# A change to a kernel

A Trainium2 kernel in raw Bass. Each change is traced through the code before it is run; then its result is given, and at the end why.

## The inputs

From the reference program:

~~~python
kernel_name = 'mk_lm_tower_d2_tok_ids4096_r4_b8214f'
~~~

The reference program's inputs, by name, type and shape:

~~~text
x: int32 [2, 1024]
L0_tok_dim_embedding: float32 [50257, 8]
L0_tok_compatibility: float32 [8, 8]
L0_attn_Wq: float32 [1024, 1024]
L0_attn_Wk: float32 [1024, 256]
L0_attn_Wv: float32 [1024, 256]
L0_attn_Wo: float32 [1024, 1024]
L0_ffn_W_base: float32 [1024, 1024]
L0_ffn_b_base: float32 [1024]
L0_ffn_W_router: float32 [8, 1024]
L0_ffn_A: float32 [8, 16, 1024]
L0_ffn_B: float32 [8, 1024, 16]
L1_attn_Wq: float32 [1024, 1024]
L1_attn_Wk: float32 [256, 1024]
L1_attn_Wv: float32 [256, 1024]
L1_attn_Wo: float32 [1024, 1024]
L1_ffn_A: float32 [8, 16, 1024]
L1_ffn_B: float32 [8, 1024, 16]
L1_ffn_Wr: float32 [8, 1024]
L1_ffn_br: float32 [8]
~~~

## The kernel

This version passes the check below. Parts that the changes do not touch are left out, as marked.

~~~python
from contextlib import ExitStack
from itertools import count
import concourse.bass as bass
from concourse import mybir
ALU = mybir.AluOpType
ACT = mybir.ActivationFunctionType
AX_X = mybir.AxisListType.X
F32 = mybir.dt.float32
BF16 = mybir.dt.bfloat16
I32 = mybir.dt.int32
U32 = mybir.dt.uint32
ds = bass.ds
P = 128
B = 2
T = 1024
D = 1024
NT = B * T // P
TT = T // P
KD = D // P
H = 32
# ... lines 21 to 24 left out
QK = (H + HKV) * DH
QKV = QK + HKV * DH
NQK = QK // P
SPLITS = 3
# ... lines 29 to 32 left out
NE = 8
R = 16
ER = NE * R
# ... lines 36 to 38 left out
KEEP = 128
AIM = KEEP - 3.5
# ... lines 41 to 43 left out
NS = 2 * (TT - 1)
PASSES = 5
# ... lines 46 to 55 left out
def inv_sqrt(nc, dve, x, x_half, tmp, y):
    nc.vector.tensor_scalar(y.bitcast(I32), x.bitcast(I32), -0.5, float(0x5F3759DF), ALU.mult, ALU.add)
    dve.drain()
    for _ in range(3):
        nc.vector.tensor_tensor(tmp, y, y, ALU.mult)
        dve.drain()
        nc.vector.tensor_tensor(tmp, tmp, x_half, ALU.mult)
        dve.drain()
        nc.vector.scalar_tensor_tensor(out=y, in0=tmp, scalar=1.5, in1=y, op0=ALU.add, op1=ALU.mult)
        dve.drain()
def layer_norm(nc, dve, x, stats, mv, rstd, out):
# ... lines 67 to 71 left out
    v, v_half, tmp, y = (rstd[:, k:k + 1] for k in range(4))
# ... lines 73 to 75 left out
    inv_sqrt(nc, dve, v, v_half, tmp, y)
    return nc.vector.tensor_scalar(out, x, mv[:, 0:1], y, ALU.subtract, ALU.mult)
def token_map(nc, ids, embedding, compat, const, h_dram):
    with ExitStack() as ctx:
        sb = lambda n, s, d=F32: ctx.enter_context(nc.sbuf_tensor(n, s, d))
        ps = lambda n, s: ctx.enter_context(nc.psum_tensor(n, s, F32))
        sem = lambda n: ctx.enter_context(nc.semaphore(n))
# ... lines 83 to 98 left out
        with nc.Block() as block:
            @block.gpsimd
            def _(pool):
# ... lines 102 to 109 left out
            def _(sp):
# ... lines 111 to 118 left out
            def _(dve):
# ... lines 120 to 122 left out
                nc.vector.tensor_tensor(prob[:, :, :], rows[:, :, :], top[:, :].unsqueeze(2).to_broadcast([P, NT, C]),
                                        ALU.subtract).then_inc(shifted, 1)
# ... lines 125 to 140 left out
            def _(pe):
# ... lines 142 to 161 left out
            def _(act):
# ... lines 163 to 170 left out
NUMBERS = count()
def wait_alone(eng, sem, value, met, met_value):
    if isinstance(value, int):
        eng.wait_ge(sem, value)
        return
    with eng.register(f"target_{next(NUMBERS)}") as target:
        eng.reg_mov(target, value)
        eng.wait_ge(met, met_value)
        eng.wait_ge(sem, target)
def project(nc, tag, w_in, use, w_dram, const, h_dram, qk_dram, v_dram):
    with ExitStack() as ctx:
        sb = lambda n, s, d=F32: ctx.enter_context(nc.sbuf_tensor(tag + n, s, d))
        ps = lambda n, s: ctx.enter_context(nc.psum_tensor(tag + n, s, F32))
        sem = lambda n: ctx.enter_context(nc.semaphore(tag + n))
# ... lines 185 to 193 left out
        part = sb("part", [P, 2, SPLITS * QK], BF16)
# ... lines 195 to 211 left out
        with nc.Block() as block:
            @block.sync
            def _(sp):
# ... lines 215 to 245 left out
            def _(pe):
                def row_transposes(j, par):
                    pe.wait_ge(hn_ready, j + 1)
                    if not (isinstance(j, int) and j == 0):
# ... lines 250 to 253 left out
                def qkv(j, par, n):
                    if n == 0:
                        pe.wait_ge(hT_ready, j + 1)
                    if not (isinstance(j, int) and j == 0):
# ... lines 258 to 260 left out
                    for k in range(KD):
                        if isinstance(j, int) and j == 0 and n == 0:
# ... lines 263 to 266 left out
                def qk_transposes(j, par):
                    pe.wait_ge(parts_ready, j + 1)
                    if not (isinstance(j, int) and j == 0):
                        pe.wait_ge(qkT_ready, j * NQ)
                    for t, (a, n) in enumerate(TURNS):
                        if t >= 3:
                            pe.wait_ge(qkT_ready, j * NQ + (t - 2))
                        for c in range(0, n, P):
                            m = nc.tensor.transpose(ps_qk[:, t % 3, c:c + P], part[:, par, a + c:a + c + P],
                                                    ident_b[:, :])
                        m.then_inc(qkT_done, 1)
                def step(j, par, first, last):
                    qkv(j, par, 0)
                    if not first:
# ... lines 281 to 291 left out
            def _(act):
                def row_evac(j, par):
                    act.wait_ge(hT_done, j + 1)
                    if not (isinstance(j, int) and j < 2):
# ... lines 296 to 303 left out
                def step(j, par, first, last):
                    if not first:
                        if not (isinstance(j, int) and j < 3):
# ... lines 307 to 323 left out
            def _(pool):
                def step(j, par, first, last):
                    x = rot[:, par, :]
                    hi, mid, lo = (part[:, par, k * QK:(k + 1) * QK] for k in range(SPLITS))
                    if not (isinstance(j, int) and j < 2):
# ... lines 329 to 332 left out
                    nc.gpsimd.tensor_tensor(x, x, hi, ALU.subtract)
# ... lines 334 to 336 left out
                    nc.gpsimd.tensor_tensor(lo, x, mid, ALU.subtract).then_inc(parts_ready, 1)
# ... lines 338 to 345 left out
            def _(dve):
                def norm(j, par):
                    if isinstance(j, int):
# ... lines 349 to 351 left out
                    if not (isinstance(j, int) and j < 2):
# ... lines 353 to 355 left out
                def rotate(j, par, n):
# ... lines 357 to 359 left out
                    if n == 0 and not (isinstance(j, int) and j < 2):
# ... lines 361 to 373 left out
                def step(j, par, first, last):
# ... lines 375 to 378 left out
                    if not (isinstance(j, int) and j < 2):
# ... lines 380 to 391 left out
def load_queries_keys(sp, gi, q, k, qk_dram, arrived, wait=None):
# ... lines 393 to 402 left out
def load_values(sp, gi, v, v_dram, arrived, wait=None):
# ... lines 404 to 413 left out
def attention(nc, const, qk_dram, v_dram, o_dram):
    GROUPS = B * HKV
    STEPS = 2 * G * TT
    CHUNKS = [c for i in range(TT) for c in [(i, a) for a, _ in chunks((i + 1) * P)]]
    NC = len(CHUNKS)
    with ExitStack() as ctx:
        sb = lambda n, s, d=F32: ctx.enter_context(nc.sbuf_tensor("a0_" + n, s, d))
        ps = lambda n, s: ctx.enter_context(nc.psum_tensor("a0_" + n, s, F32))
        sem = lambda n: ctx.enter_context(nc.semaphore("a0_" + n))
# ... lines 423 to 434 left out
        probT_act, probT_dve, pv_done, o_ready = sem("probT_act"), sem("probT_dve"), sem("pv_done"), sem("o_ready")
        o_out = [sem("o_out0"), sem("o_out1")]
        LOADED = 16 * 17
        def steps():
# ... lines 439 to 446 left out
        PLAN = list(steps())
        IC = 2 * G * NC
        with nc.Block() as block:
            @block.sync
            def _(sp):
# ... lines 452 to 456 left out
                def store(gi, x, it):
                    store_outputs(sp, gi, o[:, x, :, :], o_dram, o_out[x],
                                  lambda: wait_alone(sp, o_ready, it * 2 * G + (x + 1) * G, const_in, 32))
# ... lines 460 to 470 left out
            def _(pe):
                pe.wait_ge(const_ready, 1)
                with pe.Fori(0, GROUPS // 2) as it:
# ... lines 474 to 491 left out
                    def turn(s, unit, i, mine):
                        pe.wait_ge(exp_done, it * STEPS + (s + 1))
                        for n, a, w in mine:
                            if n >= 2:
                                evacuated(n - 2)
                            for c in range(0, w, P):
                                mm = nc.tensor.transpose(ps_t[:, n % 2, c:c + P], prob[:, s % 2, a + c:a + c + P],
                                                         ident[:, :])
                            mm.then_inc(t_done, 1)
                    def values(s, unit, i, mine):
                        if unit >= 2 and i == 0:
                            pe.wait_ge(o_ready, it * (2 * G) + (unit - 1))
                        for n, a, w in mine:
                            evacuated(n)
                        x = unit // G
                        for b in range(i + 1):
                            mm = nc.tensor.matmul(ps_o[:, unit % 2, i * DH:(i + 1) * DH], probT[:, s % 2, b * P:(b + 1) * P],
                                                  v[:, x, b * DH:(b + 1) * DH], start=(b == 0), stop=(b == i))
                        mm.then_inc(pv_done, 1)
                    scores(*PLAN[0])
                    scores(*PLAN[1])
                    for s in range(STEPS):
                        turn(*PLAN[s])
                        if s + 2 < STEPS:
                            scores(*PLAN[s + 2])
                        if s >= 1:
                            values(*PLAN[s - 1])
                    values(*PLAN[STEPS - 1])
            @block.scalar
            def _(act):
                with act.Fori(0, GROUPS // 2) as it:
                    def exps(s, unit, i, mine):
                        act.wait_ge(shift_ready, it * STEPS + (s + 1))
                        if s >= 2:
                            act.wait_ge(t_done, it * IC + PLAN[s - 2][3][-1][0] + 1)
                        w = (i + 1) * P
                        nc.scalar.activation(prob[:, s % 2, 0:w], ps_s[:, s % 2, 0:w], ACT.Exp, scale=SCALE,
                                             bias=shift[:, s % 16:s % 16 + 1],
                                             accum_out=total[:, unit % 2, i:i + 1]).then_inc(exp_done, 1)
# ... lines 531 to 537 left out
                    exps(*PLAN[0])
                    for s in range(STEPS):
                        if s + 1 < STEPS:
                            exps(*PLAN[s + 1])
                        evac(*PLAN[s])
            @block.vector
            def _(dve):
# ... lines 545 to 547 left out
                with dve.Fori(0, GROUPS // 2) as it:
# ... lines 549 to 563 left out
                    def normalise(unit):
                        x, m = unit // G, unit % G
                        dve.wait_ge(pv_done, it * STEPS + (unit + 1) * TT)
                        nc.vector.reciprocal(inv[:, unit % 2, :], total[:, unit % 2, :])
                        dve.drain()
                        nc.vector.tensor_tensor(o[:, x, :, m * DH:(m + 1) * DH], ps_o[:, unit % 2, 0:TT * DH].rearrange("p (i c) -> p i c", c=DH),
                                                inv[:, unit % 2, :].unsqueeze(2).to_broadcast([P, TT, DH]),
                                                ALU.mult).then_inc(o_ready, 1)
                    maxima(*PLAN[0])
                    for s in range(STEPS):
# ... lines 574 to 576 left out
                        if s % TT == 2 and s > TT:
                            normalise(s // TT - 1)
                    normalise(2 * G - 1)
def kept_attention(nc, const, qk_dram, v_dram, o_dram):
    PAIRS = B * H // 2
    PPG = G // 2
    TILES = [(m, i) for m in range(2) for i in range(TT)]
    RANKED = [(m, i) for m, i in TILES if i]
    CH = [(n, m, i, a, w) for n, (m, i, a, w) in enumerate(
        (m, i, a, w) for m, i in TILES for a, w in chunks((i + 1) * P))]
    NC = len(CH)
    with ExitStack() as ctx:
        sb = lambda n, s, d=F32: ctx.enter_context(nc.sbuf_tensor("a1_" + n, s, d))
        ps = lambda n, s: ctx.enter_context(nc.psum_tensor("a1_" + n, s, F32))
        sem = lambda n: ctx.enter_context(nc.semaphore("a1_" + n))
        ident, bias_f = sb("ident", [P, P]), sb("bias_f", [P, P])
        ident_b, bias_b = sb("ident_b", [P, P], BF16), sb("bias_b", [P, P], BF16)
        table = sb("table", [P, 4, NS])
        iota = sb("iota", [P, 8])
        q, k, v = sb("q", [P, 2, G, T], BF16), sb("k", [P, 2, T], BF16), sb("v", [P, TT * DH])
        x = sb("x", [P, 2, 2 * SEG])
        prob = sb("prob", [P, 2, 2 * SEG])
        probT = sb("probT", [P, 2, T])
        o = sb("o", [P, TT, G * DH])
        sign = sb("sign", [P, SEG], BF16)
        above = sb("above", [P, 2, T], BF16)
        below = sb("below", [P, 2, T])
        top, shift = sb("top", [P, 2, 2 * TT]), sb("shift", [P, 2, 2 * TT])
# ... lines 605 to 613 stand in the diff
        rank, nine = sb("rank", [P, NS]), sb("nine", [P, NS, 9])
        hot, pick = sb("hot", [P, NS, 8]), sb("pick", [P, NS, 8])
        limit, follow = sb("limit", [P, NS]), sb("follow", [P, NS])
        fail, failT = sb("fail", [P, 32]), sb("failT", [P, 32])
        fail2, fail2T, flag, any_flag = sb("fail2", [P, 32]), sb("fail2T", [P, 32]), sb("flag", [P, 32], I32), sb("any", [P, 1], I32)
        best, floor = sb("best", [P, 8]), sb("floor", [P, 1])
        ps_s, ps_t, ps_o = ps("ps_s", [P, 2, 2 * BANK]), ps("ps_t", [P, 3, BANK]), ps("ps_o", [P, 2 * TT, DH])
        const_in, const_ready = sem("const_in"), sem("const_ready")
        qk_in, v_in, o_out = sem("qk_in"), sem("v_in"), sem("o_out")
        s_done, x_ready = sem("s_done"), sem("x_ready")
        t_ready, signs_done = sem("t_ready"), sem("signs_done")
        exp_done, prob_ready = sem("exp_done"), sem("prob_ready")
        turn_done, probT_ready, pv_done, o_ready = sem("turn_done"), sem("probT_ready"), sem("pv_done"), sem("o_ready")
        def ps_seg(m, i):
            return m * SEG + off(i)
        def stages(s):
            return dict(score=s + 1 < PAIRS, search=0 <= s < PAIRS, keep=0 <= s - 1 < PAIRS, value=0 <= s - 2 < PAIRS)
        ALL = dict(score=True, search=True, keep=True, value=True)
        FIRST_LOOP, LOOPS = 4, (PAIRS - 6) // 2
        def over_slots(eng, slot):
# ... lines 634 to 638 left out
            for s in range(FIRST_LOOP + 2 * LOOPS, PAIRS + 2):
                slot(s, s % 2, stages(s))
        def share(seq, part, parts):
            return seq[len(seq) * part // parts:len(seq) * (part + 1) // parts]
        with nc.Block() as block:
            @block.sync
            def _(sp):
                sp.dma_start(ident[:, :], const["ident"]).then_inc(const_in, 16)
                sp.dma_start(bias_f[:, :], const["causal"]).then_inc(const_in, 16)
                sp.dma_start(table[:, :, :], const["search"].rearrange("p (a n) -> p a n", a=4)).then_inc(const_in, 16)
# ... lines 649 to 654 left out
                def group(g, ahead, more):
                    if ahead:
                        load_next(g + 1)
                    store_outputs(sp, g, o[:, :, :], o_dram, o_out,
                                  lambda: wait_alone(sp, o_ready, g * PPG + PPG, const_in, 64))
# ... lines 660 to 668 left out
            def _(pe):
                pe.wait_ge(const_ready, 1)
                def slot(s, par, st):
                    def scores(n):
                        m, i = TILES[n]
                        if n == 0 and (1 - par) == 0:
                            pe.wait_ge(qk_in, (s + 1) * 128 + 256)
                        if not (isinstance(s, int) and s < 0 and n < 2):
# ... lines 677 to 685 left out
                    def turn(n, m, i, a, w):
                        if not (isinstance(s, int) and s == 2 and n < 3):
                            pe.wait_ge(probT_ready, (s - 2) * NC + (n - 2))
                        for c in range(0, w, P):
                            at = ps_seg(m, i) + a + c
                            mm = nc.tensor.transpose(ps_t[:, n % 3, c:c + P], prob[:, par, at:at + P], ident[:, :])
                        mm.then_inc(turn_done, 1)
                    def values(n):
                        m, i = TILES[n]
                        last = [c for c in CH if c[1:3] == (m, i)][-1][0]
                        pe.wait_ge(probT_ready, (s - 2) * NC + (last + 1))
                        for b in range(i + 1):
# ... lines 698 to 731 stand in the diff
                        at, w = ps_seg(m, i), (i + 1) * P
                        if i:
                            ins = nc.scalar.activation(prob[:, y, at:at + w], x[:, y, at:at + w], ACT.Exp, scale=SCALE,
                                                       bias=shift[:, y, n:n + 1])
                        else:
                            ins = nc.scalar.activation(prob[:, y, at:at + w], x[:, y, at:at + w], ACT.Exp, scale=SCALE,
                                                       bias=shift[:, y, n:n + 1], accum_out=total[:, y, n:n + 1])
                        ins.then_inc(exp_done, 1)
                    def evac(n, m, i, a, w):
                        act.wait_ge(turn_done, (s - 2) * NC + (n + 1))
                        tile = TILES.index((m, i))
# ... lines 743 to 762 stand in the diff
                dve.wait_ge(const_in, 64)
                nc.vector.tensor_copy(ident_b[:, :], ident[:, :])
                nc.vector.tensor_copy(bias_b[:, :], bias_f[:, :]).then_inc(const_ready, 1)
                nc.vector.memset(state[:, :, :, :], AIM)
                nc.vector.memset(fail[:, :], 0.0)
                nc.vector.memset(fail2[:, :], 0.0)
                nc.vector.memset(floor[:, :], MASKED)
                dve.drain()
                quantile, per_count, keys, half_cols = (table[:, k_, :] for k_ in range(4))
                def slot(s, par, st):
                    y = 1 - par
                    t, count = state[:, par, 0, :], state[:, par, 2, :]
                    def start(z):
                        t0 = state[:, z, 0, :]
                        dve.drain()
                        for n, (m, i) in enumerate(RANKED):
                            at = ps_seg(m, i)
                            step = 1 if i == 1 else 2 if i < 4 else 4
                            nc.vector.bn_stats(stats[:, n, :], x[:, z, at:at + i * P:step])
                        nc.vector.tensor_scalar(shift[:, z, :], top[:, z, :], -SCALE, None, ALU.mult)
                        dve.drain()
                        for n in range(NS):
                            nc.vector.bn_aggr(mv[:, n, :], stats[:, n, :])
                        dve.drain()
                        nc.vector.tensor_scalar(var[:, :], mv[:, :, 1], 1e-20, None, ALU.add)
                        nc.vector.tensor_scalar(var_h[:, :], mv[:, :, 1], 1e-20, -0.5, ALU.add, ALU.mult)
                        dve.drain()
                        inv_sqrt(nc, dve, var[:, :], var_h[:, :], tmp[:, :], rs[:, :])
# ... lines 791 to 819 stand in the diff
                        nc.vector.tensor_scalar(open_[:, :], tmp[:, :], 3.6 ** 2, None, ALU.is_gt)
                        if p == 0:
                            nc.vector.scalar_tensor_tensor(out=new[:, :], in0=count, scalar=-AIM, in1=dev[:, :],
                                                           op0=ALU.add, op1=ALU.mult)
# ... lines 824 to 843 stand in the diff
                            ins.then_inc(t_ready, 1)
                    def rank_steps(n):
                        m, i = RANKED[n]
                        at, w, r = ps_seg(m, i), (i + 1) * P, n % 2
                        tl = state[:, y, 0, n:n + 1]
                        return (
                            lambda: nc.vector.tensor_scalar(above[:, r, 0:w], x[:, y, at:at + w], tl, None, ALU.is_ge,
                                                            ALU.add, accum_out=exact[:, n:n + 1]),
                            lambda: nc.vector.scalar_tensor_tensor(out=below[:, r, 0:w], in0=above[:, r, 0:w],
                                                                   scalar=MASKED, in1=x[:, y, at:at + w], op0=ALU.mult,
                                                                   op1=ALU.add),
                            lambda: nc.vector.max(nine[:, n, 1:9], below[:, r, 0:w]),
                        )
                    def rank_some(part, parts):
                        mine = share(list(range(NS)), part, parts)
                        todo = [rank_steps(n) for n in mine]
                        for c in range(len(mine) + 2):
                            for d in (2, 1, 0):
                                if 0 <= c - d < len(mine):
                                    todo[c - d][d]()
                            dve.drain()
                    def choose():
                        tl = state[:, y, 0, :]
                        nc.vector.tensor_scalar(rank[:, :], exact[:, :], -1.0, float(KEEP), ALU.mult, ALU.add)
                        nc.vector.tensor_copy(nine[:, :, 0], tl)
                        dve.drain()
                        nc.vector.tensor_tensor(hot[:, :, :], iota[:, :].unsqueeze(1).to_broadcast([P, NS, 8]),
                                                rank[:, :].unsqueeze(2).to_broadcast([P, NS, 8]), ALU.is_equal)
                        dve.drain()
                        nc.vector.tensor_tensor(pick[:, :, :], hot[:, :, :], nine[:, :, 0:8], ALU.mult)
                        dve.drain()
                        nc.vector.tensor_reduce(limit[:, :], pick[:, :, :], AX_X, ALU.add)
                        nc.vector.tensor_tensor(hot[:, :, :], hot[:, :, :], nine[:, :, 1:9], ALU.mult)
                        dve.drain()
                        nc.vector.tensor_reduce(follow[:, :], hot[:, :, :], AX_X, ALU.add)
                        dve.drain()
                        nc.vector.tensor_tensor(fail[:, 0:NS], follow[:, :], limit[:, :], ALU.is_ge)
                        dve.drain()
                        nc.vector.transpose(failT[:, :], fail[:, :])
                        dve.drain()
                        nc.vector.tensor_reduce(fail2[:, 0:1], failT[:, :], AX_X, ALU.max)
                        dve.drain()
                        nc.vector.transpose(fail2T[:, :], fail2[:, :])
                        dve.drain()
                        nc.vector.tensor_copy(flag[:, :], fail2T[:, :])
                        nc.vector.tensor_reduce(any_flag[:, :], fail2T[:, :], AX_X, ALU.max)
                        dve.drain()
# ... lines 891 to 897 left out
                    def select_exactly(n):
# ... lines 899 to 912 left out
                        nc.vector.copy_predicated(x[:, y, at:at + w], lost, floor[:, :].to_broadcast([P, w]))
                        dve.drain()
                    def keep(n):
                        m, i = TILES[n]
                        if i == 0:
                            return
                        r = RANKED.index((m, i))
                        at, w = ps_seg(m, i), (i + 1) * P
                        dve.wait_ge(exp_done, (s - 1) * (2 * TT) + (n + 1))
                        nc.vector.scalar_tensor_tensor(out=prob[:, y, at:at + w], in0=x[:, y, at:at + w],
                                                       scalar=limit[:, r:r + 1], in1=prob[:, y, at:at + w],
                                                       op0=ALU.is_ge, op1=ALU.mult,
                                                       accum_out=total[:, y, n:n + 1]).then_inc(prob_ready, 1)
                    def fetch(n):
                        m, i = TILES[n]
                        at, w = ps_seg(m, i), (i + 1) * P
# ... lines 929 to 936 stand in the diff
                                if st["keep"] and n == 1:
                                    dve.drain()
                                fetch(n - 1)
                            if st["keep"]:
                                dve.drain()
                    def normalise():
                        dve.wait_ge(pv_done, (s - 2) * (2 * TT) + 2 * TT)
                        nc.vector.reciprocal(inv[:, :], total[:, par, :])
                        dve.drain()
                        for m in range(2):
                            c = (2 * par + m) * DH
                            ins = nc.vector.tensor_tensor(
                                o[:, :, c:c + DH], ps_o[:, m * TT:(m + 1) * TT, :],
                                inv[:, m * TT:(m + 1) * TT].unsqueeze(2).to_broadcast([P, TT, DH]), ALU.mult)
                        ins.then_inc(o_ready, 1)
                    def exact_where_needed():
                        with dve.If_ne(raised(any_flag), 0):
                            wait_alone(dve, exp_done, (s - 1) * (2 * TT) + 2 * TT, const_in, 64)
                            for n in range(NS):
                                with dve.If_ne(raised(flag[:, n:n + 1]), 0):
                                    select_exactly(n)
# ... lines 958 to 986 stand in the diff
    top2 = base_dram is not None
    AR = ER + NE
    with ExitStack() as ctx:
        sb = lambda n, s, d=F32: ctx.enter_context(nc.sbuf_tensor(tag + n, s, d))
        ps = lambda n, s: ctx.enter_context(nc.psum_tensor(tag + n, s, F32))
        sem = lambda n: ctx.enter_context(nc.semaphore(tag + n))
        ident = sb("ident", [P, P])
        iota = sb("iota", [P, NE])
        wo = sb("wo", [P, KD, D])
        base = sb("base", [P, KD, D]) if top2 else None
        ar = sb("ar", [P, KD, AR])
        bT = sb("bT", [P, D])
        bias = sb("bias", [P, D if top2 else NE])
# ... lines 1000 to 1002 left out
        low, lowT = sb("low", [P, ER]), sb("lowT", [P, P])
# ... lines 1004 to 1008 left out
        part = sb("part", [P, 2])
# ... lines 1010 to 1019 left out
        with nc.Block() as block:
            @block.sync
            def _(sp):
# ... lines 1023 to 1029 left out
                sp.dma_start(bias[:, :], bias_dram.partition_broadcast(P)).then_inc(rest_in, 16)
# ... lines 1031 to 1052 left out
            def _(pe):
                def out_transposes(j, par):
                    pe.wait_ge(o_in[par], (j - par) * 8 + 16)
                    if not (isinstance(j, int) and j == 0):
# ... lines 1057 to 1060 left out
                def out_project(j, par):
                    pe.wait_ge(oT_ready, j + 1)
                    if not (isinstance(j, int) and j == 0):
                        pe.wait_ge(added, j)
                    for a, n in chunks(D):
                        for k in range(KD):
                            if isinstance(j, int) and j == 0 and a == 0:
# ... lines 1068 to 1077 left out
                def down(j, par):
                    pe.wait_ge(hT_ready, j + 1)
                    if not (isinstance(j, int) and j == 0):
# ... lines 1081 to 1085 left out
                def dense(j, par):
                    if not (isinstance(j, int) and j == 0):
# ... lines 1088 to 1092 left out
                def up(j, par):
                    pe.wait_ge(low_ready, j + 1)
                    nc.tensor.transpose(ps_l[:, 0:P], low[:, :], ident[:, :]).then_inc(lowT_done, 1)
                    if not top2 and not (isinstance(j, int) and j == 0):
# ... lines 1097 to 1102 left out
                def step(j, par, first, last):
# ... lines 1104 to 1107 left out
                    if top2:
                        if first:
# ... lines 1110 to 1121 left out
            def _(act):
# ... lines 1123 to 1127 left out
                def out_evac(j):
                    if not (isinstance(j, int) and j == 0):
                        act.wait_ge(wo_done, j)
                    evac(j, oT_done, oT, oT_ready)
                def row_evac(j):
                    if not (isinstance(j, int) and j == 0):
                        act.wait_ge(lowT_done, j)
                    evac(j, hT_done, hT, hT_ready)
                def step(j, par, first, last):
                    act.wait_ge(neg_ready, j + 1)
                    nc.scalar.activation(expd[:, :], logit[:, :], ACT.Exp, bias=neg[:, :],
                                         accum_out=total[:, :]).then_inc(exp_done, 1)
# ... lines 1140 to 1142 left out
                    if not first:
# ... lines 1144 to 1151 left out
            def _(dve):
                def residual(j, par):
# ... lines 1154 to 1157 left out
                    if not (isinstance(j, int) and j == 0):
                        dve.wait_ge(hT_done, j)
                    layer_norm(nc, dve, h[:, par, :], stats[:, :], mv[:, :], rstd[:, :], hn[:, :]).then_inc(hn_ready, 1)
                def route(j, par):
# ... lines 1162 to 1164 left out
                    else:
                        nc.vector.tensor_tensor(logit[:, :], ps_a[:, ER:AR], bias[:, 0:NE], ALU.add)
# ... lines 1167 to 1171 left out
                    if top2:
# ... lines 1173 to 1182 left out
                        nc.vector.tensor_scalar(part[:, :], best[:, 0:2], inv[:, :], LORA, ALU.mult, ALU.mult)
                        dve.drain()
                        nc.vector.tensor_scalar(one[:, :], iota[:, :], at_f[:, 0:1], part[:, 0:1], ALU.is_equal,
                                                ALU.mult)
                        nc.vector.tensor_scalar(mix[:, :], iota[:, :], at_f[:, 1:2], part[:, 1:2], ALU.is_equal,
# ... lines 1188 to 1195 left out
                    if not (isinstance(j, int) and j == 0):
                        dve.wait_ge(lowT_done, j)
                    nc.vector.tensor_tensor(low[:, :].rearrange("p (e r) -> p e r", r=R),
# ... lines 1199 to 1201 left out
                def finish(j, par):
                    if not (isinstance(j, int) and j < 2):
                        dve.wait_ge(y_out[par], (j - par) * 8)
                    if top2:
                        nc.vector.tensor_tensor(h[:, par, :], h[:, par, :], bias[:, :], ALU.add)
# ... lines 1207 to 1209 left out
                def step(j, par, first, last):
                    route(j, par)
                    if not last:
                        residual(j + 1, 1 - par)
                    finish(j, par)
                dve.wait_ge(rest_in, 16 * ab_loads)
                residual(0, 0)
                step(0, 0, True, False)
                step(1, 1, False, False)
                with dve.Fori(0, (NT - 4) // 2) as r:
                    for c in (2, 3):
                        step(r * 2 + c, c % 2, False, False)
                step(NT - 2, 0, False, False)
# ... lines 1223 to 1229 stand in the diff
    rope = np.concatenate([cos, cos, -sin, sin], axis=1).astype(np.float32)
    rope = rope.reshape(TT, P, 2 * DH).transpose(1, 0, 2).reshape(P, TT * 2 * DH)
    causal = np.where(np.arange(P)[None, :] > np.arange(P)[:, None], MASKED, 0.0).astype(np.float32)
    row = np.arange(P)[:, None]
# ... lines 1234 to 1241 stand in the diff
    iota = np.broadcast_to(np.arange(16, dtype=np.float32), (P, 16))
    return {"ident": np.eye(P, dtype=np.float32), "rope": np.ascontiguousarray(rope), "causal": causal,
            "search": np.ascontiguousarray(search), "iota": np.ascontiguousarray(iota)}
def build(nc, t, out, const, layers=9):
    dram = lambda n, s, d=F32: nc.dram_tensor(n, s, d, kind="Internal").ap()
    h0, h1 = dram("h0", (B * T, D)), dram("h1", (B * T, D))
    qk0, v0, o0 = dram("qk0", (SPLITS * QK, B * T), BF16), dram("v0", (P, HKV * NT * DH)), dram("o0", (B * T, D))
    qk1, v1, o1 = dram("qk1", (SPLITS * QK, B * T), BF16), dram("v1", (P, HKV * NT * DH)), dram("o1", (B * T, D))
    with ExitStack() as ctx:
        w_in = [ctx.enter_context(nc.semaphore(f"w_in{k}")) for k in range(KD)]
        token_map(nc, t["ids"], t["embedding"], t["compat"], const, h0)
# ... lines 1253 to 1261 left out
def dump(nc, h, out):
    with nc.sbuf_tensor("dump", [P, NT * D], F32) as x, nc.semaphore("dump_a") as a, nc.Block() as block:
        @block.sync
        def _(sp):
# ... lines 1266 to 1270 left out
def kernel(**inputs):
    import numpy as np
    import concourse.bacc as bacc
    from concourse.bass_utils import run_bass_kernel_spmd as run
    x = {k: np.asarray(v) for k, v in inputs.items()}
    arrays = {
# ... lines 1277 to 1279 left out
        "wqkv0": np.concatenate([x["L0_attn_Wq"], x["L0_attn_Wk"], x["L0_attn_Wv"]], axis=1),
        "wo0": x["L0_attn_Wo"],
        "ar0": np.concatenate([x["L0_ffn_A"].reshape(ER, D), x["L0_ffn_W_router"]], axis=0).T,
# ... lines 1283 to 1285 left out
        "wqkv1": np.concatenate([x["L1_attn_Wq"], x["L1_attn_Wk"], x["L1_attn_Wv"]], axis=0).T,
        "wo1": x["L1_attn_Wo"].T,
        "ar1": np.concatenate([x["L1_ffn_A"].reshape(ER, D), x["L1_ffn_Wr"]], axis=0).T,
# ... lines 1289 to 1294 left out
    for group, aps in ((arrays, taps), (consts, tabs)):
        for name, a in group.items():
            a = np.ascontiguousarray(a)
            feed[f"in_{name}"] = a
            aps[name] = nc.dram_tensor(f"in_{name}", a.shape, mybir.dt.from_np(a.dtype), kind="ExternalInput").ap()
# ... lines 1300 to 1303 left out
~~~

## The check

Each version is built for the chip and then run in the instruction-level simulator with its race detector on. The run must end, and the outputs must be finite and agree with the reference within bounds. A version can fail by a data race, a semaphore race, a deadlock, NaN or inf, wrong values, a read of memory that it has not written, or a refusal by the build. The simulator fills memory that was never written with NaN and refuses most reads of bytes that still belong to an earlier tile.

## Change 1, to the kernel above

~~~diff
--- before.py
+++ after.py
@@ -605,9 +605,9 @@
         total, inv = sb("total", [P, 2, 2 * TT]), sb("inv", [P, 2 * TT])
         stats, mv = sb("stats", [P, NS, 6]), sb("mv", [P, NS, 2])
         var, var_h, tmp, rs, dev = (sb(n, [P, NS]) for n in ("var", "var_h", "tmp", "rs", "dev"))
-        signs = sb("signs", [P, NS])
+        signs = sb("signs", [P, 2, NS])
         state = sb("state", [P, 2, 4, NS])
-        bracket = sb("bracket", [P, 2, 2, NS])
+        bracket = sb("bracket", [P, 2, 2, 2, NS])
         side = sb("side", [P, 2, NS], I32)
         span, new, open_ = sb("span", [P, 2, NS]), sb("new", [P, NS]), sb("open", [P, NS], I32)
         exact = sb("exact", [P, NS])
@@ -698,34 +698,41 @@
                             mm = nc.tensor.matmul(ps_o[:, n, :], probT[:, n % 2, b * P:(b + 1) * P],
                                                   v[:, b * DH:(b + 1) * DH], start=(b == 0), stop=(b == i))
                         mm.then_inc(pv_done, 1)
+                    def head_values(m):
+                        first = m * TT
+                        for n in range(first, first + TT):
+                            for c in CH:
+                                if c[1:3] == TILES[n]:
+                                    turn(*c)
+                            if n > first:
+                                values(n - 1)
+                        values(first + TT - 1)
                     if st["value"]:
                         if par == 0:
                             pe.wait_ge(v_in, (s - 2) * 8 + 16)
                         pe.wait_ge(prob_ready, (s - 2) * NS + NS)
                         if not (isinstance(s, int) and s == 2):
                             pe.wait_ge(o_ready, s - 2)
-                        for n in range(2 * TT):
-                            for c in CH:
-                                if c[1:3] == TILES[n]:
-                                    turn(*c)
-                            if n:
-                                values(n - 1)
-                        values(2 * TT - 1)
+                        head_values(0)
                     if st["score"]:
                         for n in range(2 * TT):
                             scores(n)
+                    if st["value"]:
+                        head_values(1)
                 over_slots(pe, slot)
             @block.scalar
             def _(act):
                 def slot(s, par, st):
                     def count(p):
+                        if p == 0:
+                            act.drain()
                         act.wait_ge(t_ready, s * PASSES + (p + 1))
                         for n, (m, i) in enumerate(RANKED):
                             at, w = ps_seg(m, i), (i + 1) * P
                             if n == TT - 1:
                                 act.drain()
                             ins = nc.scalar.activation(sign[:, off(i):off(i) + w], x[:, par, at:at + w], ACT.Sign, scale=-1.0,
-                                                       bias=state[:, par, 0, n:n + 1], accum_out=signs[:, n:n + 1])
+                                                       bias=state[:, par, 0, n:n + 1], accum_out=signs[:, par, n:n + 1])
                         ins.then_inc(signs_done, 1)
                     def exps(n, y):
                         m, i = TILES[n]
@@ -743,20 +750,22 @@
                         if tile >= 2 or not (isinstance(s, int) and s == 2):
                             act.wait_ge(pv_done, (s - 2) * (2 * TT) + (tile - 1))
                         nc.scalar.copy(probT[:, tile % 2, a:a + w], ps_t[:, n % 3, 0:w]).then_inc(probT_ready, 1)
-                    EARLY = 3
+                    EXPS = [range(0, TT), range(TT, TT + 4), range(TT + 4, 2 * TT), (), ()]
+                    EVACS = [(), (0,), (), (1,), ()]
+                    if st["keep"] and not st["search"]:
+                        act.wait_ge(t_ready, PAIRS * PASSES)
                     for p in range(PASSES):
                         if st["search"]:
                             count(p)
-                        if p < EARLY:
-                            if st["keep"]:
-                                if p == 0 and not st["search"]:
-                                    act.wait_ge(t_ready, PAIRS * PASSES)
-                                    act.wait_ge(o_ready, s - 2)
-                                for n in share(list(range(2 * TT)), p, EARLY):
-                                    exps(n, 1 - par)
-                            if st["value"]:
-                                for c in share(CH, p, EARLY):
+                        if st["value"]:
+                            for c in CH:
+                                if c[1] in EVACS[p]:
                                     evac(*c)
+                        if st["keep"]:
+                            if p == 0 and not (isinstance(s, int) and s < 3):
+                                act.wait_ge(o_ready, s - 2)
+                            for n in EXPS[p]:
+                                exps(n, 1 - par)
                 over_slots(act, slot)
             @block.vector
             def _(dve):
@@ -791,29 +800,29 @@
                         nc.vector.tensor_tensor(dev[:, :], var[:, :], rs[:, :], ALU.mult)
                         dve.drain()
                         nc.vector.tensor_tensor(tmp[:, :], dev[:, :], quantile, ALU.mult)
-                        nc.vector.scalar_tensor_tensor(out=bracket[:, 0, 0, :], in0=dev[:, :], scalar=-2.5,
+                        nc.vector.scalar_tensor_tensor(out=bracket[:, z, 0, 0, :], in0=dev[:, :], scalar=-2.5,
                                                        in1=mv[:, :, 0], op0=ALU.mult, op1=ALU.add)
-                        nc.vector.tensor_copy(bracket[:, 0, 1, :], keys)
+                        nc.vector.tensor_copy(bracket[:, z, 0, 1, :], keys)
                         for m in range(2):
-                            nc.vector.tensor_copy(bracket[:, 1, 0, m * (TT - 1):(m + 1) * (TT - 1)],
+                            nc.vector.tensor_copy(bracket[:, z, 1, 0, m * (TT - 1):(m + 1) * (TT - 1)],
                                                   top[:, z, m * TT + 1:(m + 1) * TT])
-                        nc.vector.memset(bracket[:, 1, 1, :], 0.0)
+                        nc.vector.memset(bracket[:, z, 1, 1, :], 0.0)
                         dve.drain()
                         nc.vector.tensor_tensor(tmp[:, :], tmp[:, :], mv[:, :, 0], ALU.add)
                         nc.vector.tensor_tensor(dev[:, :], dev[:, :], per_count, ALU.mult)
                         dve.drain()
-                        nc.vector.tensor_tensor(t0, tmp[:, :], bracket[:, 1, 0, :], ALU.min).then_inc(t_ready, 1)
+                        nc.vector.tensor_tensor(t0, tmp[:, :], bracket[:, z, 1, 0, :], ALU.min).then_inc(t_ready, 1)
                     def narrow(p):
                         dve.wait_ge(signs_done, s * PASSES + (p + 1))
-                        nc.vector.scalar_tensor_tensor(out=count, in0=signs[:, :], scalar=-0.5, in1=half_cols,
+                        nc.vector.scalar_tensor_tensor(out=count, in0=signs[:, par, :], scalar=-0.5, in1=half_cols,
                                                        op0=ALU.mult, op1=ALU.add)
                         dve.drain()
                         nc.vector.tensor_tensor(side[:, :, :], state[:, par, 2:4, :], state[:, par, 1:3, :], ALU.is_gt)
                         nc.vector.tensor_scalar(tmp[:, :], count, AIM, None, ALU.subtract)
                         dve.drain()
-                        nc.vector.copy_predicated(bracket[:, :, 0, :], side[:, :, :],
+                        nc.vector.copy_predicated(bracket[:, par, :, 0, :], side[:, :, :],
                                                   t.unsqueeze(1).to_broadcast([P, 2, NS]))
-                        nc.vector.copy_predicated(bracket[:, :, 1, :], side[:, :, :],
+                        nc.vector.copy_predicated(bracket[:, par, :, 1, :], side[:, :, :],
                                                   count.unsqueeze(1).to_broadcast([P, 2, NS]))
                         nc.vector.tensor_tensor(tmp[:, :], tmp[:, :], tmp[:, :], ALU.mult)
                         dve.drain()
@@ -824,20 +833,20 @@
                             dve.drain()
                             nc.vector.tensor_tensor(new[:, :], new[:, :], t, ALU.add)
                             dve.drain()
-                            nc.vector.tensor_tensor(new[:, :], new[:, :], bracket[:, 1, 0, :], ALU.min)
+                            nc.vector.tensor_tensor(new[:, :], new[:, :], bracket[:, par, 1, 0, :], ALU.min)
                             dve.drain()
-                            nc.vector.tensor_tensor(new[:, :], new[:, :], bracket[:, 0, 0, :], ALU.max)
+                            nc.vector.tensor_tensor(new[:, :], new[:, :], bracket[:, par, 0, 0, :], ALU.max)
                         else:
-                            nc.vector.tensor_tensor(span[:, :, :], bracket[:, 0, :, :], bracket[:, 1, :, :],
+                            nc.vector.tensor_tensor(span[:, :, :], bracket[:, par, 0, :, :], bracket[:, par, 1, :, :],
                                                     ALU.subtract)
                             dve.drain()
                             nc.vector.reciprocal(rs[:, :], span[:, 1, :])
-                            nc.vector.scalar_tensor_tensor(out=new[:, :], in0=bracket[:, 0, 1, :], scalar=-AIM,
+                            nc.vector.scalar_tensor_tensor(out=new[:, :], in0=bracket[:, par, 0, 1, :], scalar=-AIM,
                                                            in1=span[:, 0, :], op0=ALU.add, op1=ALU.mult)
                             dve.drain()
                             nc.vector.tensor_tensor(new[:, :], new[:, :], rs[:, :], ALU.mult)
                             dve.drain()
-                            nc.vector.tensor_tensor(new[:, :], bracket[:, 0, 0, :], new[:, :], ALU.subtract)
+                            nc.vector.tensor_tensor(new[:, :], bracket[:, par, 0, 0, :], new[:, :], ALU.subtract)
                         dve.drain()
                         ins = nc.vector.copy_predicated(t, open_[:, :], new[:, :])
                         if p < PASSES - 1:
@@ -929,8 +938,8 @@
                         dve.wait_ge(s_done, (s + 1) * (2 * TT) + (n + 1))
                         nc.vector.tensor_scalar(x[:, y, at:at + w], ps_s[:, n % 2, 0:w], 1.0, None, ALU.mult, ALU.max,
                                                 accum_out=top[:, y, n:n + 1]).then_inc(x_ready, 1)
-                    def keep_and_fetch(part, parts):
-                        for n in share(list(range(2 * TT + 1)), part, parts):
+                    def keep_and_fetch(steps):
+                        for n in steps:
                             if st["keep"] and n < 2 * TT:
                                 keep(n)
                             if st["score"] and n >= 1:
@@ -958,29 +967,28 @@
                                 dve.nop()
                         dve.nop()
                         dve.drain()
-                    RANK, REST = 3, PASSES - 3
-                    if st["search"]:
-                        for p in range(PASSES):
-                            if st["keep"] and p < RANK:
-                                rank_some(p, RANK)
-                                if p == RANK - 1:
-                                    choose()
-                                    exact_where_needed()
-                            if p >= RANK:
-                                keep_and_fetch(p - RANK, REST)
+                    def part(p):
+                        if st["keep"]:
+                            if p < 2:
+                                rank_some(p, 2)
+                            if p == 2:
+                                choose()
+                                exact_where_needed()
+                        if p == 2:
+                            keep_and_fetch(range(0, TT - 1))
+                        if p == 3:
+                            keep_and_fetch(range(TT - 1, 2 * TT + 1))
+                        if p == 4:
+                            if st["score"]:
+                                start(y)
+                            if st["value"]:
+                                normalise()
+                            dve.drain()
+                    for p in range(PASSES):
+                        part(p)
+                        if st["search"]:
                             narrow(p)
                             dve.drain()
-                    else:
-                        if st["keep"]:
-                            rank_some(0, 1)
-                            choose()
-                            exact_where_needed()
-                        keep_and_fetch(0, 1)
-                    if st["value"]:
-                        normalise()
-                    if st["score"]:
-                        start(y)
-                        dve.drain()
                 flags = (dve.alloc_register("flag_sum"), dve.alloc_register("flag_one"))
                 over_slots(dve, slot)
 def mixture(nc, tag, w_in, use, wo_dram, ar_dram, b_dram, base_dram, bias_dram, const, h_dram, o_dram, out_dram):
@@ -1223,7 +1231,7 @@
                 step(NT - 1, 1, False, True)
 def constants():
     import numpy as np
-    from statistics import NormalDist
+    from math import erf, sqrt
     inv_freq = (np.float32(1.0) / np.float32(10000.0) ** (np.arange(HALF, dtype=np.float32) / np.float32(HALF)))
     ang = np.arange(T, dtype=np.float32)[:, None] * inv_freq[None, :].astype(np.float32)
     cos, sin = np.cos(ang), np.sin(ang)
@@ -1234,8 +1242,11 @@
     tile = np.tile(np.arange(1, TT), 2)[None, :]
     keys = tile * P + row + 1
     share = np.clip(1 - AIM / keys, 0.02, 0.98)
-    nd = NormalDist()
-    z = np.vectorize(nd.inv_cdf)(share)
+    low, high = np.full(share.shape, -4.0), np.full(share.shape, 4.0)
+    for _ in range(40):
+        z = (low + high) / 2
+        under = np.vectorize(lambda a: (1 + erf(a / sqrt(2))) / 2)(z) < share
+        low, high = np.where(under, z, low), np.where(under, high, z)
     slope = keys * np.exp(-z * z / 2) / np.sqrt(2 * np.pi)
     half = (tile + 1) * (P / 2) + 0.0 * row
     search = np.stack([z, 1 / slope, keys, half], axis=1).reshape(P, 4 * NS).astype(np.float32)
~~~

### Trace

1. The hunks, in order.
 - `signs` becomes [P,2,NS] and `bracket` becomes [P,2,2,2,NS].
 - PE: values are split by `head_values(0)`, the scores, then `head_values(1)`. This touches `ps_t`, `ps_o`, `probT`, `turn_done` and `pv_done`.
 - ACT `count`: a drain at p == 0, and the accumulator goes to `signs[:, par]`.
 - ACT schedule: the `EXPS` and `EVACS` tables, with waits on `t_ready` and `o_ready` rearranged.
 - DVE `start` and `narrow`: a parity index on `bracket` and `signs`.
 - `keep_and_fetch` takes a range.
 - DVE schedule: ranking in passes 0 and 1, keep/fetch in 2 and 3, `start` and `normalise` before `narrow(4)`.
 - Host constants: bisection with `erf` replaces `NormalDist`.

2. Space. With TT=8, NS=14, SEG=36·128=4608 and DH=32, the large tiles are: q 16384, k 4096, v 1024, x 73728, prob 73728, probT 8192, o 4096, sign 9216, above 4096, below 8192. That is 202752 bytes. Identities and biases add 1536 and the small tiles about 5080 after growth, giving 209368. The Trainium skill's SBUF page gives about 208 KiB usable. The growth is 56+224=280 bytes, so about 3,400 remain and moderate rounding fits.

3. `t_ready` values. Slot -1 runs `start`, giving 1. Slot 0: narrow(0..3) gives 2..5, with `start` in part 4 giving 6 before narrow(4). `count(0)` of slot 1 waits for 1·5+1=6. In general `start` supplies 5(s+1)+1. The last value is 5·PAIRS, which is what ACT waits for in slot PAIRS. All increments are on DVE, and each threshold has one meaning.

4. Can `count(0)` of slot s+1 now overlap narrow(4) of slot s? Yes. `count` writes signs[y], while narrow reads signs[par]. `count` reads state[y,0] and x[y], while narrow writes state[par,0]. `start(y)` writes bracket[y], while narrow uses bracket[par]. The shared `sign` scratch loses its indirect order through `signs_done`, but the new `act.drain()` at p == 0 restores it.

5. Scratch shared by `start(y)` and narrow(4): tmp, rs. `dev` must live until narrow(0) of the next slot, and narrow touches `dev` only under `if p == 0`. narrow(4) overwrites tmp and rs, whose last reader in `start` is the min into t0. Part 4 ends with `dve.drain()`, and narrow(3) was drained before it. state[y,0] was last read by ranking and `choose` in parts 0 to 2.

6. shift[y], rewritten by `start`: exps of slot s read it for tiles 0..15. `keep(15)` waits for exp_done (s-1)·16+16 in part 3, so all the readers are finished.

7. x[y] overwritten by fetch. The ranges are 0..6 and 7..16. At n=1, keep(1) waits for exp 2, drains, then fetch(0) runs. At n=6, fetch(5) follows keep(5). At n=7, keep(7) then fetch(6). At n=8, keep returns, and fetch(7) follows keep(7) and its drain. At n=9, keep(9) covers exp of tile 8 before fetch(8). At n=16, fetch(15). No tile is skipped at the split.

8. Does `exact_where_needed` in part 2 hang? It may wait for all 16 exps before narrow(2). ACT issues exps 0..7 at p=0, 8..11 at p=1 and 12..15 after count(2). count(2) waits for 5s+3, which narrow(1) supplied. Evacuation of head 0 at p=1 needs only PE's `head_values(0)`, whose waits are on prob_ready and o_ready of the previous slot. No cycle.

9. Head 1. PE runs the scores first, each released by fetches in parts 2 and 3. DVE needs exp_done 16, already issued by ACT at p=2, then narrow(3) needs count(3), which precedes head 1's evacuation. ACT then evacuates chunks 12..23. `normalise` in part 4 waits for pv_done (s-2)·16+16, reachable from there.

10. Chunk counters. NC=24, 12 per head. Head 0 turns 0..11 then values(7); head 1 turns 12..23, values(8) to values(15). turn(12) waits for 10 evacuations. Evacuating tile 8 into probT[0] waits for pv_done 7, which is values(6), the last reader of that half. 24 is a multiple of 3, so ps_t rotation is unbroken. `c[1]` is m, so the `EVACS` filter picks the right head.

11. ps_o is 16·32 fp32, one bank. Both heads' matmuls write it, and DVE reads it only after pv_done 16. PE returns only after `o_ready` s-2. By the Trainium skill's PSUM page `start` clears bits over the bank, yet each value group finishes before the next begins, even with scores between heads.

12. total[y] is written by exps tiles 0 and 8. Its previous reader is `normalise` in slot s-1, which makes o_ready (s-1)-2+1 = s-2. That is the value ACT waits for from s=3; in slots 1 and 2 nothing read it yet. prob[y] was read by transposes of slot s-1, and ACT waited for `turn_done` on all 24 of those chunks there.

13. SP loads. Does placing head 1 after the scores make a load cycle? Scores at slot 2g+3 need queries and keys of group g+2. If that load sat behind a wait for group g's last values, it would hang. The deciding lines 649-654 and 660-668 are left out. The printed `normalise` has no wait for `o_out`, which is consistent with the value load following the store, but that order is not printed. The verdict does not rest on it, and some doubt stays.

14. Tail slots. At s=PAIRS, exps wait for the final t_ready, and keep, values and `normalise` run without narrow. At s=PAIRS+1 only `head_values`, evacuation and `normalise` run; all passes of the loop are legal with `search` false. rank_some(p,2) takes 7 tiles each, ending in a drain, and narrow does not touch exact, nine, above or below.

15. Constants. 40 halvings of width 8 leave z accurate to about 1e-11, with share clipped to 0.02..0.98, inside ±4. Shape [P,14] is kept, so the table matches.

16. Forecast. The riskiest new access is ACT's `count(0)` of the next slot beside narrow(4). The parity index on `signs` and `bracket` and the `act.drain()` close it. The remaining risk is the unseen SP load order; a pass is expected.

Verdict before the run: it passes the check (chance of passing: 82 in 100).

### Result

The version passed the check.

## Why change 1 passed

A near version failed with a data race:

~~~text
RaceCondition: Single-core race (core 0)
WRITE(a1_total) without proper synchronization with prior op READ(a1_total) which is DVE instruction #3601, but this WRITE is only synchronized with DVE instructions through #3600.
Prior Instruction I-12244 : DVE Reciprocal wait:S[a1_pv_done]>=16 out=[dt.float32@a1_inv_set:[[16, 128], [1, 16]]] in=[dt.float32@a1_total_set:[[32, 128], [1, 16]]] 
[cut]
~~~

From that version to this one:

~~~diff
--- before.py
+++ after.py
@@ -755,5 +755,4 @@
                     if st["keep"] and not st["search"]:
                         act.wait_ge(t_ready, PAIRS * PASSES)
-                        act.wait_ge(o_ready, s - 2)
                     for p in range(PASSES):
                         if st["search"]:
@@ -764,4 +763,6 @@
                                     evac(*c)
                         if st["keep"]:
+                            if p == 0 and not (isinstance(s, int) and s < 3):
+                                act.wait_ge(o_ready, s - 2)
                             for n in EXPS[p]:
                                 exps(n, 1 - par)
~~~

The riskiest access is ACT's accumulator write to `total[:, y, ...]` in `exps` tiles 0 and 8. In the original order, `normalise()` ran before `start(y)`. The `t_ready` increment that ends `start` therefore came after the `reciprocal` and a drain, and `count(0)` of the next slot waited for it.

The change puts `start(y)` first in part 4, so `t_ready` no longer covers the read. In slot 2, `start` raises it to 5·3+1 = 16, and only then does DVE wait for `pv_done` 16 and read `total[:, 0, :]`. ACT in slot 3 has y = 0 and can pass `count(0)` on that 16.

The near version waited for `o_ready` only under `st["keep"] and not st["search"]`, so slot 3 skipped it. That fits the message: DVE ordered through #3600, the `Reciprocal` #3601 not. The writer is cut, so likely the slot 3 `exps(0, 0)`.

This version waits `act.wait_ge(o_ready, s - 2)` at p == 0 from slot 3 on. Slot 3 needs 1, and slot 2's final `tensor_tensor`, issued after the reciprocal and a drain, gives it. Slots 1 and 2 need no wait, since the first `normalise` is in slot 2. The rule comes from the message: a write must be ordered after the prior read.

On a chip. No chip run of this version is shown, and a pass in the simulator leaves that open.

The trace in hindsight. The forecast was right. Step 12 decided it, though step 16 ranked `count(0)` beside narrow(4) as riskier than `total`, where the near version failed. Step 5 is false in a detail: "tmp and rs, whose last reader in `start` is the min into t0". The min reads `tmp` and `bracket`; the last printed reader of `rs` in `start` is the multiply into `dev`. Its finding stands, since a drain follows that multiply. Step 8 is incomplete where it gives the waits of `head_values(0)` as `prob_ready` and `o_ready`: the slot also waits for `v_in` at par 0, and `turn` and `values` wait for `probT_ready`. The same evacuations of ACT supply `probT_ready`, the load behind `v_in` is in left-out lines, and the pass settles that neither hangs. The recounts of 209368 bytes, 24 chunks and `t_ready` 5·PAIRS hold. Step 13 rested on left-out SP lines and kept a doubt about a load cycle; the pass settles that the run ends. Step 2 took G, DH and SEG from left-out lines, and the build settles that the space suffices.

To carry over. When a change moves a buffer's last read behind the semaphore increment that used to cover it, check every later writer of that buffer for another wait, in the steady slots as well as the tail.
